# A change to a kernel

A Trainium2 kernel in raw Bass. Each change is traced through the code before it is run; then its result is given, and at the end why.

## The inputs

From the reference program:

~~~python
kernel_name = 'mk_vit_tower_d1_tok_img768_r4_33a39f'
~~~

The reference program's inputs, by name, type and shape:

~~~text
x: float32 [64, 224, 224, 3]
L0_tok_W: float32 [768, 192]
L0_tok_b: float32 [192]
L0_tok_class_token: float32 [192]
L0_tok_pos_emb: float32 [197, 192]
L0_attn_Wqkv: float32 [192, 576]
L0_attn_bqkv: float32 [576]
L0_attn_Wout: float32 [192, 192]
L0_attn_bout: float32 [192]
L0_ffn_gate_weight: float32 [16, 192]
L0_ffn_Wg: float32 [16, 768, 192]
L0_ffn_Wu: float32 [16, 768, 192]
L0_ffn_Wd: float32 [16, 192, 768]
L0_ffn_Ws_g: float32 [384, 192]
L0_ffn_Ws_u: float32 [384, 192]
L0_ffn_Ws_d: float32 [192, 384]
~~~

## The kernel

This version passes the check below. Parts that the changes do not touch are left out, as marked.

~~~python
from contextlib import ExitStack
import concourse.bass as bass
from concourse import mybir
ALU = mybir.AluOpType
ACT = mybir.ActivationFunctionType
AX = mybir.AxisListType
F32 = mybir.dt.float32
F32R = mybir.dt.float32r
BF16 = mybir.dt.bfloat16
F16 = mybir.dt.float16
I32 = mybir.dt.int32
P = 128
# ... lines 13 to 15 left out
TOK = GRID * GRID + 1
T1 = TOK - P
TILES = ((0, P), (P, T1))
D = 192
KH = D // 2
DPATCH = PATCH * PATCH * 3
KC = DPATCH // P
HEADS = 12
HH = HEADS // 2
# ... lines 25 to 27 left out
DH = D // HEADS
VW = KH + HH
EPS = 1e-5
N = IMAGES * TOK
E = 16
CAP = (N * 2 + E - 1) // E
NBLK = (N + P - 1) // P
NPAD = NBLK * P
CHUNKS = 8
F_EXP = 4 * D
FT = F_EXP // P
F_SH = F_EXP // 2
FS = F_SH // P
# ... lines 41 to 44 left out
assert CAP * CHUNKS == N and CAP == 4 * ST_N
def wait(eng, sem, value):
    if isinstance(value, int) and value <= 0:
        return
    eng.wait_ge(sem, value)
class SharedWeights:
    def __init__(self, nc, ctx):
        def sb(name, shape, dt=F32):
            return ctx.enter_context(nc.sbuf_tensor(name, shape, dt))
        self.raw = sb("w_raw", [P, 2, XT, F_SH])
        self.gu = sb("w_gu", [P, 2, WT, F_SH], F32R)
        self.d_raw = sb("wd_raw", [P, FS, D])
        self.d = sb("w_d", [P, FS, 2, D], F32R)
# ... lines 58 to 61 left out
def stage_a(nc, dram, ws):
    ctx = ExitStack()
    with ctx:
        def sb(name, shape, dt=F32):
            return ctx.enter_context(nc.sbuf_tensor(name, shape, dt))
        def sem(name):
            return ctx.enter_context(nc.semaphore(name))
# ... lines 69 to 75 left out
        bout = sb("bout", [P, D])
# ... lines 77 to 81 left out
        sel_sum = sb("sel_sum", [VW, KH])
        minus_half = sb("minus_half", [P, 2])
        of_head = sb("of_head", [KH, HH])
# ... lines 85 to 101 left out
        vz = [sb(f"vz{u}", [P, 2, HEADS, VW]) for u in range(2)]
# ... lines 103 to 106 left out
        o_raw = [sb(f"o_raw{u}", [VW, 2, TOK]) for u in range(2)]
        rec = sb("rec", [VW, 2, TOK])
# ... lines 109 to 114 left out
        tab = [sb(f"tab{u}", [P, 2, ROW]) for u in range(2)]
        x2T = [sb(f"x2T{u}", [KH, 2, TOK]) for u in range(2)]
        ex = sb("ex", [E, TOK])
        ex1 = sb("ex1", [E, TOK])
        sT = [sb(f"sT{u}", [E, TOK]) for u in range(2)]
        ps_max = [ctx.enter_context(nc.psum_tensor(f"ps_max{i}", [P, 512], F32)) for i in range(3)]
        ps_st = [ctx.enter_context(nc.psum_tensor(f"ps_st{i}", [P, 512], F32)) for i in range(2)]
# ... lines 122 to 127 stand in the diff
        const_dve = sem("const_dve")
        pad_out = sem("pad_out")
        cls_ld = sem("cls_ld")
        passed = sem("passed")
        pat_ld = [sem(f"pat_ld{u}") for u in range(2)]
        tok_ps = sem("tok_ps")
        h_ready = sem("h_ready")
# ... lines 135 to 144 left out
        kl_ready = sem("kl_ready")
# ... lines 146 to 158 left out
        st_ps = sem("st_ps")
        exp_done = sem("exp_done")
        sel_done = sem("sel_done")
        pv_ps = sem("pv_ps")
        pv_used = sem("pv_used")
# ... lines 164 to 174 left out
        x2T_ready = sem("x2T_ready")
# ... lines 176 to 190 left out
        UN = 9
# ... lines 192 to 205 left out
        def wait_apart(eng, s, value):
            wait(eng, s, value)
            if not isinstance(value, int):
# ... lines 209 to 211 left out
        def _(sp):
            for u in range(2):
                sp.dma_start(patches[u][:], dram["patches"][u]).then_inc(pat_ld[u], 16)
            for dst, src in ((w_tok[:], dram["tok_W"].rearrange("(c p) n -> p c n", p=P)),
# ... lines 216 to 218 left out
                             (bv[:], dram["bqkv"][None, 2 * D:3 * D].to_broadcast([P, D])),
                             (bout[:], dram["bout"][None, :].to_broadcast([P, D])),
                             (pos[:, 0, :], dram["pos"][0:P, :]),
                             (pos[0:T1, 1, :], dram["pos"][P:TOK, :]),
                             (tokb[:, 0, :], dram["tok_b"][None, :].to_broadcast([P, D])),
                             (tokb[:, 1, :], dram["tok_b"][None, :].to_broadcast([P, D]))):
# ... lines 225 to 234 left out
            def slot(s, u, a, b, c):
                v = 1 - u
                if b and not (isinstance(s, int) and s + 2 >= IMAGES):
# ... lines 238 to 243 left out
                base = (s - 1) * TOK
                if c:
                    wait_apart(sp, h2_ready, s)
                    sp.dma_start(dram["h2"][bass.ds(base, P), :], h2[v][:, 0, :]).then_inc(h2_out[v], 16)
                    sp.dma_start(dram["h2"][bass.ds(base + P, T1), :], h2[v][0:T1, 1, :]).then_inc(h2_out[v], 16)
                if a:
                    wait_apart(sp, st_ps, UN * s)
# ... lines 251 to 257 left out
                    wait_apart(sp, kl_ready, s + 2)
# ... lines 259 to 263 left out
                if c:
                    wait_apart(sp, x2T_ready, s)
                    sp.dma_start(dram["x2T"].rearrange("(k p) n -> p k n", p=KH)[:, :, bass.ds(base, TOK)], x2T[v][:])\
# ... lines 267 to 270 left out
                if c:
                    wait_apart(sp, sT_ready, s)
                    sp.dma_start(dram["sT"][:, bass.ds(base, TOK)], sT[v][:]).then_inc(sT_out[v], 16)
                    wait_apart(sp, tab_x, s)
                    wait_apart(sp, sc_ready, s)
                    sp.dma_start(dram["tab"][bass.ds(base, P), :], tab[v][:, 0, :]).then_inc(tab_out[v], 16)
                    sp.dma_start(dram["tab"][bass.ds(base + P, T1), :], tab[v][0:T1, 1, :]).then_inc(tab_out[v], 16)
# ... lines 278 to 285 left out
        def _(pool):
            made = [0]
            def made_one(ins):
                made[0] += 1
                ins.then_inc(const_pool, 1)
                pool.wait_ge(const_pool, made[0])
            for t, val in ((ident, 0.0), (minus_half, -0.5), (mv1, 0.0), (of_head, 1.0)):
                made_one(pool.memset(t[:], val))
            made_one(pool.affine_select(out=ident[:], in_=ident[:], compare_op=ALU.not_equal, fill=1.0, base=0,
                                        pattern=[[-1, P]], channel_multiplier=1))
            made_one(pool.affine_select(out=of_head[:], in_=of_head[:], compare_op=ALU.is_ge, fill=0.0, base=0,
                                        pattern=[[-DH, HH]], channel_multiplier=1))
            made_one(pool.affine_select(out=of_head[:], in_=of_head[:], compare_op=ALU.is_ge, fill=0.0,
                                        base=DH - 1, pattern=[[DH, HH]], channel_multiplier=-1))
            assert made[0] == CONST_EARLY
            for t, val in ((sel_sum, 0.0), (mask0, 0.0), (pad_scores, -1.0), (mv2, 0.0), (rec, 0.0),
                           (vz[0], 0.0), (vz[1], 0.0)):
                made_one(pool.memset(t[:], val))
            for u in range(2):
                made_one(pool.memset(q_rows[u][:].bitcast(F32), 0.0))
                made_one(pool.memset(k_rows[u][:].bitcast(F32), 1.0))
            made_one(pool.affine_select(out=sel_sum[:].rearrange("p (j d) -> p j d", j=HH),
                                        in_=sel_sum[:].rearrange("p (j d) -> p j d", j=HH),
                                        compare_op=ALU.not_equal, fill=1.0, base=-KH,
                                        pattern=[[-1, HH], [0, DH]], channel_multiplier=1))
            made_one(pool.affine_select(out=mask0[:], in_=mask0[:], compare_op=ALU.is_ge, fill=BIG, base=0,
                                        pattern=[[0, 2], [-1, P]], channel_multiplier=1))
            for u in range(2):
                ones = vz[u][:, :, :, KH:VW].rearrange("p t (a j) c -> p (t a) j c", a=2)
                made_one(pool.affine_select(out=ones, in_=ones, compare_op=ALU.not_equal, fill=1.0, base=0,
                                            pattern=[[0, 4], [1, HH], [-1, HH]], channel_multiplier=0))
            made_one(pool.tensor_copy(ident_bf[:], ident[:]))
            assert made[0] == CONST_POOL, made[0]
            pool.wait_ge(const_ld, 16 * CONST_LOADS)
            def slot(s, u, a, b, c):
                v = 1 - u
                if a:
                    wait(pool, var1_s, s + 2)
                    pool.tensor_tensor(rstd1[:], var1[:], minus_half[:], ALU.pow).then_inc(rstd1_s, 1)
                if b:
                    wait(pool, h_ready, s + 1)
                    wait(pool, h2_ready, s - 1)
                    bo = bout[:, None, :].to_broadcast([P, 2, D])
                    pool.tensor_tensor(h_res[u][:, 0, :], h[u][:, 0, :], bout[:], ALU.add)
                    pool.tensor_tensor(h_res[u][0:T1, 1, :], h[u][0:T1, 1, :], bout[0:T1, :], ALU.add)\
                        .then_inc(hres_ready, 1)
                if c:
                    wait(pool, var2_s, s)
                    pool.tensor_tensor(rstd2[:], var2[:], minus_half[:], ALU.pow).then_inc(rstd2_s, 1)
                if b:
                    for unit in range(UN):
                        g, part = divmod(unit, 3)
                        wait_apart(pool, exp_done, UN * s + unit + 1)
                        if part < 2:
                            hd = 4 * g + 2 * part
                            x = pt0[u][:, hd:hd + 2, 0:P]
# ... lines 342 to 345 left out
                        pool.affine_select(out=x, in_=x, compare_op=ALU.is_ge, fill=0.0, base=0,
                                           pattern=[[0, n], [1, w]], channel_multiplier=-1).then_inc(sel_done, 1)
# ... lines 348 to 352 left out
        def _(act):
            act.wait_ge(const_ld, 16 * CONST_LOADS)
            def slot(s, u, a, b, c):
                v = 1 - u
                def exps(g):
                    if g == 0:
                        wait(act, pv_ps, 2 * (s - 1))
                    for part in range(3):
                        unit = 3 * g + part
                        bank = st_banks[part]
                        wait(act, st_ps, UN * s + unit + 1)
                        if part < 2:
                            hd = 4 * g + 2 * part
                            act.activation(pt0[u][:, hd:hd + 2, :],
                                           bank[:, 0:2 * TP].rearrange("p (j t) -> p j t", j=2)[:, :, 0:TOK], ACT.Exp,
                                           scale=DH ** -0.5).then_inc(exp_done, 1)
                        else:
                            act.activation(pt1[u][0:T1, 4 * g:4 * g + 4, :],
                                           bank[0:T1, :].rearrange("p (j t) -> p j t", j=4)[:, :, P - 1 - T1:P - 1],
                                           ACT.Exp, scale=DH ** -0.5).then_inc(exp_done, 1)
                if a:
                    wait(act, xnT_ps, s + 2)
                    wait(act, v_ps, s)
                    act.activation(xnT[v][:], ps7[0:KH, 0:ST_N].rearrange("p (a t) -> p a t", a=2), ACT.Copy)\
                        .then_inc(xnT_ready, 1)
                if b:
                    wait(act, mT_ps, s + 1)
                    if not isinstance(s, int) or s >= 2:
                        wait(act, mrow_ld[u], (s - u) * 8)
                    act.activation(mT[u][:], ps_max[0][0:HEADS, 0:TOK], ACT.Copy, scale=-1.0).then_inc(mT_ready, 1)
                if a:
                    wait(act, q_ps, s + 2)
                    if not isinstance(s, int) or s >= 1:
# ... lines 386 to 391 left out
                    for half in range(2):
                        last = act.activation(k_h[v][:, half, :], ps7[0:KH, half * TOK:(half + 1) * TOK],
# ... lines 394 to 398 left out
                if c:
                    wait(act, x2T_ps, s)
                    if not isinstance(s, int) or s >= 3:
                        wait(act, x2T_out[v], (s - 1 - v) * 8)
                    act.activation(x2T[v][:], ps7[0:KH, 0:ST_N].rearrange("p (a t) -> p a t", a=2), ACT.Copy)\
                        .then_inc(x2T_ready, 1)
                if a:
                    if isinstance(s, int) and s == -1:
                        act.wait_ge(const_pool, CONST_POOL)
                    wait(act, k_ready, s + 2)
                    for j in range(PP):
                        last = act.activation(k_rows[v][0:32, :, j, 0:TOK], k_h[v][32 * j:32 * (j + 1)].bitcast(F32),
                                              ACT.Copy)
                    last.then_inc(krows_ready, 1)
                if b:
                    exps(2)
                def raw(half):
# ... lines 416 to 422 stand in the diff
                if c:
                    wait(act, lg_ps, s)
                    wait(act, ex1_s, s - 1)
                    act.activation(ex[:], ps5[0:E, 0:TOK], ACT.Exp, scale=-1.0).then_inc(lg_used, 1)
                if b:
                    raw(1)
                if c:
                    wait(act, sT_ps, s)
                    if not isinstance(s, int) or s >= 3:
                        wait(act, tab_out[v], (s - 1 - v) * 16)
                    for t, (_, n) in enumerate(TILES):
                        last = act.activation(tab[v][0:n, t, SC0:ROW], ps6[0:n, t * E:(t + 1) * E], ACT.Copy)
                    last.then_inc(sc_ready, 1)
            def split_weights():
                act.wait_ge(ws.loaded, 48)
                act.activation(ws.gu[:, :, 0:XT, :], ws.raw[:], ACT.Copy).then_inc(ws.high, 1)
                act.activation(ws.d[:, :, 0, :], ws.d_raw[:], ACT.Copy).then_inc(ws.high, 1)
            slots(act, slot, split_weights)
        @block.vector
        def _(dve):
# ... lines 443 to 463 left out
            def slot(s, u, a, b, c):
                v = 1 - u
                def reciprocals(half, i, w):
                    wait(dve, pv_used, 2 * i + half + 1)
                    if half == 0:
                        wait(dve, bc_ps, i)
                    last = vec.reciprocal(rec[KH:VW, half, :], o_raw[w][KH:VW, half, :])
                    if half == 1:
                        last.then_inc(rec_ready, 1)
                def maxima(lo, hi):
                    for m in range(lo, hi):
# ... lines 475 to 479 left out
                        vec.tensor_reduce(mx[0:n, t, 2 * pair:2 * pair + 2],
                                          ps_max[m % 3][0:n, 0:2 * TP].rearrange("p (j t) -> p j t", j=2)[:, :, 0:keys],
# ... lines 482 to 497 left out
                if c:
                    wait(dve, bc_ps, s)
                    wait(dve, wo_ps, s - 2)
                    vec.tensor_tensor(oT[v][:], o_raw[v][0:KH, :, :],
# ... lines 502 to 520 left out
                if c:
                    wait(dve, wo_ps, s)
                    if not isinstance(s, int) or s >= 3:
# ... lines 524 to 543 left out
                if c:
                    wait(dve, rstd2_s, s)
                    if not isinstance(s, int) or s >= 3:
# ... lines 547 to 551 left out
                if a:
                    low_part(k_l, k_h, ps7, bk, k_ready, kl_ready)
                    if isinstance(s, int) and s == -1:
                        dve.wait_ge(const_pool, CONST_POOL)
                    wait(dve, st_ps, UN * s)
# ... lines 557 to 564 left out
                    for t, (_, n) in enumerate(TILES):
                        for half in range(2):
                            dst = vz[v][0:n, t, half * HH:(half + 1) * HH, :].rearrange("p j c -> p (j c)")
                            dst = bass.AP(tensor=dst.tensor, offset=dst.offset,
                                          ap=[list(dst.ap[0]), [VW + DH, HH], [1, DH]])
                            col = t * D + half * KH
                            last = vec.tensor_tensor(dst, ps5[0:n, col:col + KH].rearrange("p (j d) -> p j d", j=HH),
                                                    bv[0:n, half * KH:(half + 1) * KH]
                                                    .rearrange("p (j d) -> p j d", j=HH), ALU.add)
                    last.then_inc(v_ready, 1)
                if c:
# ... lines 576 to 582 left out
                    if not isinstance(s, int) or s >= 3:
# ... lines 584 to 594 left out
        def _(pe):
# ... lines 596 to 604 left out
            def slot(s, u, a, b, c):
                v = 1 - u
                def embed(lo, hi):
                    for i in range(lo, hi):
                        t, k = divmod(i, KC)
                        t0, n = TILES[t]
                        if i == 0:
                            wait(pe, pat_ld[v], (s + 1 - v) * 8 + 16)
                            if isinstance(s, int) and s <= 1:
# ... lines 614 to 616 left out
                        last = mm(ps5[0:n, t * D:(t + 1) * D], patches[v][:, k, t0:t0 + n], w_tok[:, k, :],
                                  start=k == 0, stop=k == KC - 1)
                    if hi == 2 * KC:
                        last.then_inc(tok_ps, 1)
                def masked(m):
                    pair, t = divmod(m, 2)
                    half, j = divmod(pair, PP)
# ... lines 624 to 629 stand in the diff
                    mm(bank[0:n, 0:2 * TP].rearrange("p (j t) -> p j t", j=2)[:, :, t0:t0 + n], ident_bf[0:n, 0:n],
                       mask0[0:n, :, 0:n], start=False, stop=True).then_inc(mx_ps, 1)
                def sums():
                    wait(pe, rec_ready, s)
                    if isinstance(s, int) and s == 1:
                        wait(pe, ql_ready, s + 1)
                    else:
# ... lines 637 to 652 left out
                if isinstance(s, int) and s == 0:
# ... lines 654 to 657 left out
                for m in range(MX):
                    if b:
                        masked(m)
                    if a and m < 6:
                        embed(EMBED[m], EMBED[m + 1])
                    if c and m == 6:
                        sums()
                    if c and m in (8, 10):
# ... lines 666 to 675 stand in the diff
                    for t, (t0, n) in enumerate(TILES):
                        last = nc.tensor.transpose(ps_max[0][0:HEADS, t0:t0 + n], mx[0:n, t, :], ident[0:n, 0:n])
                    last.then_inc(mT_ps, 1)
                def project(which, bank, done):
                    for half in range(2):
                        for k in range(2):
                            col = which * D + half * KH
                            last = mm(bank[0:KH, half * TOK:(half + 1) * TOK], w_qkv[:, k, col:col + KH],
                                      xnT[v][:, k, :], start=k == 0, stop=k == 1)
                    last.then_inc(done, 1)
                def scores(g):
                    if g == 0:
                        wait(pe, mrow_ld[u], (s - u) * 8 + 16)
                        wait(pe, pv_used, 2 * s)
                    for part in range(3):
                        unit = 3 * g + part
                        bank = st_banks[part]
                        wait(pe, exp_done, UN * s + unit - 2)
                        if part < 2:
                            half, j = divmod(2 * g + part, PP)
                            last = mm(bank[:, 0:2 * TP], k_rows[u][:, half, j, 0:P], q_rows[u][:, half, j, :, :],
                                      start=True, stop=True)
                        else:
                            for i in range(2):
                                half, j = divmod(2 * g + i, PP)
                                last = mm(bank[0:T1, i * 2 * P:(i + 1) * 2 * P], k_rows[u][:, half, j, P:TOK],
                                          q_rows[u][:, half, j, :, TP - P:TP], start=i == 0, stop=i == 1)
                        last.then_inc(st_ps, 1)
                if a:
# ... lines 705 to 710 left out
                    project(1, ps7, k_ps)
# ... lines 712 to 720 left out
                            last = mm(ps5[0:n, t * D:(t + 1) * D], xnT[v][:, k, t0:t0 + n], w_qkv[:, k, 2 * D:3 * D],
                                      start=k == 0, stop=k == 1)
                    last.then_inc(v_ps, 1)
                if b:
                    scores(1)
                if c:
                    wait(pe, xn2_ready, s)
# ... lines 728 to 752 stand in the diff
                    if a:
                        wait(pe, v_ready, s + 2)
                    else:
                        wait(pe, h2_ready, s)
                    for k in range(2):
                        last = mm(ps5[0:E, 0:TOK], w_gate[:, k, :], x2T[v][:, k, :], start=k == 0, stop=k == 1)
                    last.then_inc(lg_ps, 1)
# ... lines 760 to 772 left out
CH = ST_N
SH_CHUNKS = N // CH
STEPS = 32
GT = (CAP + P - 1) // P
LAST = CAP - (GT - 1) * P
IDX_GROUPS = ((0, 3), (3, 6), (6, 9), (9, 12), (12, GT))
assert SH_CHUNKS == 2 * E and STEPS == 4 * (SH_CHUNKS // 4)
# ... lines 780 to 785 left out
def stage_s(nc, dram, idx_all, ws):
    ctx = ExitStack()
    with ctx:
        def sb(name, shape, dt=F32):
            return ctx.enter_context(nc.sbuf_tensor(name, shape, dt))
        def sem(name):
            return ctx.enter_context(nc.semaphore(name))
# ... lines 793 to 798 left out
        hidh = [sb(f"hidh{u}", [P, FS, CH], F32R) for u in range(2)]
        hidl = [sb(f"hidl{u}", [P, FS, CH], F32R) for u in range(2)]
        os_ = [sb(f"os{u}", [P, 4, D]) for u in range(2)]
        s1 = sb("s1", [P, CAP])
        hits = sb("hits", [P, CAP], BF16)
# ... lines 804 to 813 left out
        keep_run = sb("keep_run", [NBLK, E * P])
# ... lines 815 to 817 left out
        before = sb("before", [NBLK, 2 * E])
# ... lines 819 to 821 left out
        earlier = sb("earlier", [NBLK, NBLK])
        ones = sb("ones", [NBLK, NBLK])
        rank = sb("rank", [NBLK, E, P + 1], F16)
        slot_no = sb("slot_no", [NBLK, CAP], F16)
        ge = sb("ge", [NBLK, CAP], F16)
        onehot = sb("onehot", [NBLK, CAP], F16)
        jcol = sb("jcol", [P, GT])
# ... lines 829 to 833 left out
        ps_d = [ctx.enter_context(nc.psum_tensor(f"ps_d{i}", [P, 512], F32)) for i in range(2)]
        ps_i = [ctx.enter_context(nc.psum_tensor(f"ps_i{i}", [P, 512], F32)) for i in range(2)]
        wld = sem("wld")
        s_ld = sem("s_ld")
        cst = sem("cst")
# ... lines 839 to 847 left out
        hl_ready = sem("hl_ready")
# ... lines 849 to 860 left out
        thr_ld = sem("thr_ld")
        rk = sem("rk")
        rk_ps = sem("rk_ps")
        oh_ge = sem("oh_ge")
        oh_s = sem("oh_s")
        ix_ps = sem("ix_ps")
        ix_used = sem("ix_used")
# ... lines 868 to 873 stand in the diff
            if not isinstance(value, int):
                eng.sem_inc(passed, 1)
        def chunks(eng, chunk, middle):
            half = SH_CHUNKS // 2
            for lo_c, hi_c, second in ((0, half, False), (half, SH_CHUNKS, True)):
                start = lo_c
                if not second:
                    for c in range(2):
                        chunk(c, c % 2, False)
                    start = lo_c + 2
                stop = hi_c - 2 if second else hi_c
                with eng.Fori(0, (stop - start) // 2) as it:
                    for u in range(2):
                        chunk(it * 2 + (start + u), (start + u) % 2, second)
                if second:
                    for c in range(hi_c - 2, hi_c):
                        chunk(c, c % 2, True)
                else:
                    middle()
        block = ctx.enter_context(nc.Block())
        @block.sync
        def _(sp):
# ... lines 896 to 912 left out
            def chunk(c, u, second):
                more = not (isinstance(c, int) and c + 1 >= SH_CHUNKS)
                if not (isinstance(c, int) and c + 2 >= SH_CHUNKS):
                    wait_apart(sp, xl_ready, c + 1)
                    load_x(c + 2, u)
                if not (isinstance(c, int) and c == 0):
# ... lines 919 to 928 left out
            def middle():
                sp.wait_ge(thr_s, STEPS)
                sp.dma_start(dram["thr"], thr[0:P:CHUNKS, :].bitcast(F32)).then_inc(thr_st, 16)
                sp.wait_ge(thr_st, 16)
                sp.dma_start(thr_b[:], dram["thr"].rearrange("e one -> one e").to_broadcast([NBLK, E]))\
                    .then_inc(thr_ld, 16)
            chunks(sp, chunk, middle)
            for i in range(2):
                store(SH_CHUNKS - 1, 1, i)
            for u in range(2):
                sp.wait_ge(os_out[u], 64 * SH_CHUNKS // 2)
        @block.gpsimd
        def _(pool):
            made = [0]
            def made_one(ins):
                made[0] += 1
                ins.then_inc(cst, 1)
                pool.wait_ge(cst, made[0])
            made_one(pool.memset(same_expert[:], 1.0))
            v = same_expert[:].rearrange("p (e c) -> p e c", e=E)
            made_one(pool.affine_select(out=v, in_=v, compare_op=ALU.is_ge, fill=0.0, base=0,
                                        pattern=[[-CHUNKS, E], [0, CHUNKS]], channel_multiplier=1))
            made_one(pool.affine_select(out=v, in_=v, compare_op=ALU.is_ge, fill=0.0, base=CHUNKS - 1,
                                        pattern=[[CHUNKS, E], [0, CHUNKS]], channel_multiplier=-1))
            made_one(pool.memset(ones[:], 1.0))
# ... lines 954 to 971 stand in the diff
                    pool.wait_ge(xl_ready, 1)
                elif not isinstance(c, int) or c > 1:
                    wait(pool, hl_ready, FS * (c - 1))
                pool.tensor_tensor(xs[u][W64:P, 1, :], xr[u][W64:P, 1, :], xs[u][W64:P, 1, :].bitcast(F32),
                                   ALU.subtract).then_inc(x1_ready, 1)
                wait(pool, x1_ready, c + 1)
                pool.tensor_tensor(xs[u][:, 2, :], xr[u][:, 2, :], xs[u][:, 2, :].bitcast(F32), ALU.subtract)\
                    .then_inc(xl_ready, 1)
            def low(c, u, f):
                wait(pool, hh_ready, FS * c + f + 1)
                pool.tensor_tensor(hidl[u][:, f, :], prod[(u + f) % 2][:], hidh[u][:, f, :].bitcast(F32),
                                   ALU.subtract).then_inc(hl_ready, 1)
            split_x(0, 0)
            def chunk(c, u, second):
                if not (isinstance(c, int) and c + 1 >= SH_CHUNKS):
# ... lines 987 to 993 stand in the diff
                wait(act, xs_ld[u], (c - u) * 32 + 64)
                wait(act, g_ps, FS * (c - 1))
                act.activation(xs[u][:], xr[u][:], ACT.Copy).then_inc(xh_ready, 1)
            def silu(c, u, f):
                wait(act, g_ps, FS * c + f + 1)
                wait(act, prod_ready, FS * c + f - 1)
                act.activation(sg[(u + f) % 2][:], ps_g[(u + f) % 2][:, 0:CH], ACT.Silu).then_inc(sg_ready, 1)
            def high(c, u, f):
                wait(act, prod_ready, FS * c + f + 1)
                if f == 0:
                    wait(act, dn_ps, 4 * (c - 1))
                act.activation(hidh[u][:, f, :], prod[(u + f) % 2][:], ACT.Copy).then_inc(hh_ready, 1)
            high_x(0, 0)
            def chunk(c, u, second):
                if not (isinstance(c, int) and c + 1 >= SH_CHUNKS):
# ... lines 1009 to 1015 left out
            chunks(act, chunk, lambda: None)
        @block.vector
        def _(dve):
            vec = nc.vector
            vec.memset(thr[:], 0).then_inc(thr_init, 1)
            vec.memset(bitf[:], float(1 << 30)).then_inc(thr_init, 1)
            dve.wait_ge(thr_init, 2)
# ... lines 1023 to 1029 stand in the diff
                vec.tensor_tensor(cand[:], thr[:], biti[:], ALU.bitwise_or).then_inc(cand_s, 1)
                wait(dve, cand_s, k + 1)
                vec.tensor_scalar(hits[:], s1[:], cand[:].bitcast(F32), None, ALU.is_ge, ALU.add,
                                  accum_out=cnt[:]).then_inc(cnt_s, 1)
            def settle(k):
                wait(dve, cnt_ps, k + 1)
                vec.tensor_scalar(inc[:], ps_i[0][:, 0:1], CAP - 0.5, bitf[:], ALU.is_ge, ALU.mult)\
                    .then_inc(inc_s, 1)
# ... lines 1038 to 1043 left out
            def product(c, u, f):
                wait(dve, sg_ready, FS * c + f + 1)
                wait(dve, hl_ready, FS * c + f - 1)
                vec.tensor_tensor(prod[(u + f) % 2][:], sg[(u + f) % 2][:], ps_u[(u + f) % 2][:, 0:CH], ALU.mult)\
                    .then_inc(prod_ready, 1)
            def outputs(c, u, i):
                for t in range(2 * i, 2 * i + 2):
                    n = TILES[t % 2][1]
                    wait(dve, dn_ps, 4 * c + t + 1)
                    if t == 0:
                        wait(dve, hs_ld[u], (c - u) * 32 + 64)
                        if not isinstance(c, int) or c >= 2:
# ... lines 1056 to 1058 left out
            def make_list(j):
                wait(dve, ix_ps, NG * j)
                wait(dve, list_s, j)
                vec.tensor_scalar(ge[:], slot_no[:], lo[:, bass.ds(j, 1)], None, ALU.is_ge).then_inc(oh_ge, 1)
                wait(dve, oh_ge, j + 1)
                vec.scalar_tensor_tensor(onehot[:], slot_no[:], hi[:, bass.ds(j, 1)], ge[:], ALU.is_lt, ALU.mult)\
                    .then_inc(oh_s, 1)
            def take(j, u, g):
                t0, t1 = IDX_GROUPS[g]
                wait(dve, ix_ps, NG * j + g + 1)
                bank = ps_i[(u + g) % 2]
                for t in range(t0, t1):
                    n, c0 = rows_of(t), (t - t0) * (P + 1)
                    vec.tensor_scalar(junk[0:n, t, :], bank[0:n, c0:c0 + P], jcol[0:n, t:t + 1], None, ALU.is_le,
                                      ALU.add, accum_out=bcol[0:n, t:t + 1])
                n = rows_of(t1 - 1)
                vec.tensor_copy(acol[0:n, t0:t1],
                                bank[0:n, 0:(t1 - t0) * (P + 1)].rearrange("p (t b) -> p t b", b=P + 1)[:, :, P])\
                    .then_inc(ix_used, 1)
            def write_list(j):
                wait(dve, ix_used, NG * (j + 1) + 1)
                vec.scalar_tensor_tensor(idx_all[:, bass.ds(j * GT, GT)], acol[:], float(P), bcol[:], ALU.mult,
                                         ALU.add).then_inc(list_s, 1)
            def chunk(c, u, second):
                has_out = not (isinstance(c, int) and c == 0)
# ... lines 1084 to 1108 left out
                        outputs(c - 1, 1 - u, 1)
                    settle(2 * c + 1)
                    halve(2 * c + 1)
            def middle():
                n = [0]
                def step(ins):
                    n[0] += 1
                    ins.then_inc(rk, 1)
# ... lines 1117 to 1122 stand in the diff
                for run, op, o in ((g_run, ALU.is_gt, 0), (e_run, ALU.is_equal, E)):
                    step(vec.tensor_tensor(m3, s2[:], per_block, op))
                    step(vec.tensor_tensor_scan(run[:], keep_run[:], mask[:], 0.0, ALU.mult, ALU.add))
                    step(vec.tensor_copy(tots[:, o:o + E], run[:].rearrange("p (e b) -> p e b", e=E)[:, :, P - 1]))
                dve.wait_ge(rk_ps, 1)
                step(vec.tensor_copy(before[:], ps_i[1][0:NBLK, 0:2 * E]))
                step(vec.tensor_scalar(need[:], ps_i[1][0:NBLK, 2 * E:3 * E], -1.0, float(CAP), ALU.mult, ALU.add))
                step(vec.tensor_tensor(lo[:], before[:, E:2 * E], need[:], ALU.min))
                step(vec.tensor_tensor(lo[:], lo[:], before[:, 0:E], ALU.add))
                g3 = g_run[:].rearrange("p (e b) -> p e b", e=E)
                e3 = e_run[:].rearrange("p (e b) -> p e b", e=E)
                step(vec.tensor_tensor(g3, g3, before[:, 0:E, None].to_broadcast([NBLK, E, P]), ALU.add))
                step(vec.tensor_tensor(e3, e3, before[:, E:2 * E, None].to_broadcast([NBLK, E, P]), ALU.add))
                step(vec.tensor_tensor(e3, e3, need[:, :, None].to_broadcast([NBLK, E, P]), ALU.min))
                step(vec.tensor_tensor(rank[:, :, 0:P], g3, e3, ALU.add))
                step(vec.tensor_copy(hi[:], rank[:, :, P - 1]))
                step(vec.memset(bcol[:], 0.0))
                vec.memset(acol[:], 0.0).then_inc(ix_used, 1)
                dve.wait_ge(ix_used, 1)
            chunks(dve, chunk, middle)
            for i in range(2):
                outputs(SH_CHUNKS - 1, 1, i)
        @block.tensor
        def _(pe):
# ... lines 1147 to 1153 stand in the diff
                wait(pe, prod_ready, FS * c + f - 1)
                for m, bank in ((0, ps_g), (1, ps_u)):
                    for wt, xt in PASSES:
                        last = mm(bank[(u + f) % 2][:, 0:CH], w_gu[:, m, wt, f * P:(f + 1) * P], xs[u][:, xt, :],
                                  start=wt == 0, stop=wt == WT - 1)
                last.then_inc(g_ps, 1)
            def down(c, u, i):
                for t in range(2 * i, 2 * i + 2):
                    t0, n = TILES[t % 2]
                    cols = slice(i * TOK + t0, i * TOK + t0 + n)
                    wait(pe, hl_ready, FS * c + FS)
                    wait(pe, os_ready, 4 * c + t - 1)
                    for k in range(FS):
                        for i_, (hid, part) in enumerate(((hidh, 0), (hidh, 1), (hidl, 0))):
                            last = mm(ps_d[t % 2][0:n, 0:D], hid[u][:, k, cols], w_d[:, k, part, :],
                                      start=k == 0 and i_ == 0, stop=k == FS - 1 and i_ == 2)
# ... lines 1170 to 1173 left out
            def lists(j, u, g):
# ... lines 1175 to 1178 left out
                for t in range(t0, t1):
                    n, c0 = rows_of(t), (t - t0) * (P + 1)
                    last = mm(ps_i[(u + g) % 2][0:n, c0:c0 + P + 1], onehot[:, t * P:t * P + n],
                              rank[:, bass.ds(j, 1), :].rearrange("p e b -> p (e b)"), start=True, stop=True)
                last.then_inc(ix_ps, 1)
            def chunk(c, u, second):
                has_out = not (isinstance(c, int) and c == 0)
# ... lines 1186 to 1205 left out
            def middle():
                pe.wait_ge(rk, 6)
                mm(ps_i[1][0:NBLK, 0:2 * E], earlier[:], tots[:], start=True, stop=True)
                mm(ps_i[1][0:NBLK, 2 * E:4 * E], ones[:], tots[:], start=True, stop=True).then_inc(rk_ps, 1)
                pe.wait_ge(rk, 16)
            chunks(pe, chunk, middle)
            for i in range(2):
                down(SH_CHUNKS - 1, 1, i)
def stage_e(nc, dram, idx_all):
    ctx = ExitStack()
    with ctx:
        def sb(name, shape, dt=F32):
            return ctx.enter_context(nc.sbuf_tensor(name, shape, dt))
        def sem(name):
            return ctx.enter_context(nc.semaphore(name))
        CT = 3
        CHN = GT // CT
        FIRST = [c * CT * P for c in range(CHN)] + [CAP]
        CMAX = CAP - FIRST[CHN - 1]
# ... lines 1225 to 1231 left out
        xT = [sb(f"xT{u}", [P, XT, CAP], F32R) for u in range(2)]
# ... lines 1233 to 1244 left out
        ps_d = [ctx.enter_context(nc.psum_tensor(f"eps_d{i}", [P, 512], F32)) for i in range(2)]
        ps_t = [ctx.enter_context(nc.psum_tensor(f"eps_t{i}", [P, 512], F32)) for i in range(2)]
        cst = sem("e_cst")
# ... lines 1248 to 1265 left out
        hl_ready = sem("ehl_ready")
# ... lines 1267 to 1270 left out
        def wait_apart(eng, s, value):
            wait(eng, s, value)
            if not isinstance(value, int):
                eng.sem_inc(passed, 1)
        def order():
# ... lines 1276 to 1291 left out
            assert turn == GT and nxt == GT
# ... lines 1293 to 1296 left out
        def is_first(e, c, f):
            return isinstance(e, int) and e == 0 and c == 0 and f == 0
# ... lines 1299 to 1327 left out
        def _(pool):
            made = [0]
            def made_one(ins):
                made[0] += 1
                ins.then_inc(cst, 1)
                pool.wait_ge(cst, made[0])
            made_one(pool.memset(ident[:], 0.0))
            made_one(pool.affine_select(out=ident[:], in_=ident[:], compare_op=ALU.not_equal, fill=1.0, base=0,
                                        pattern=[[-1, P]], channel_multiplier=1))
            made_one(pool.memset(xg[0][:, GT - 1, :], 0.0))
            made_one(pool.memset(xg[1][:, GT - 1, :], 0.0))
# ... lines 1339 to 1348 left out
            def scatter(e, u, t):
                if t == 0:
                    wait(pool, idxs_ready, e + 1)
                    if not isinstance(e, int) or e >= 1:
# ... lines 1353 to 1371 left out
            def expert(e, u, more, more2):
                last_down = None
                for kind, c, t in order():
                    if kind == "gu" and c == 0 and not (isinstance(e, int) and e == 0) and t == 0:
# ... lines 1376 to 1383 left out
                    elif kind == "dn" and not (isinstance(e, int) and e == 0):
                        last_down = (e - 1, 1 - u, t)
                    elif kind == "ga" and more2:
                        gather(e + 2, u, t)
                    elif kind == "wd" and more:
# ... lines 1389 to 1395 left out
        def _(act):
            def high_x(e, u, t):
                wait(act, tr_ps, GT * e + t + 1)
                n = rows_of(t)
                act.activation(xT[u][:, :, t * P:t * P + n],
                               ps_t[(u + t) % 2][:, 0:XT * P].rearrange("p (k t) -> p k t", k=XT)[:, :, 0:n],
                               ACT.Copy).then_inc(xh_ready, 1)
            def high_d(e, u):
                wait(act, d_ld, 16 * (e + 1))
                wait(act, dn_ps, GT * (e - 1))
                act.activation(w_d[u][:, :, 0, :], wd_raw[:], ACT.Copy).then_inc(dh_ready, 1)
            def high(back, e, c, f):
                n = UNITS * (e - back) + FT * c + f
                wait(act, prod_ready, n + 1)
                act.activation(hidh[c % 2][:, f, 0:size(c)], prod[f % 2][:, 0:size(c)], ACT.Copy)\
                    .then_inc(hh_ready, 1)
            def low_y(e, u, t):
# ... lines 1413 to 1417 left out
                act.activation(y_low[(u + t) % 2][0:n, :], ps_d[(u + t) % 2][0:n, D:2 * D], ACT.Copy,
# ... lines 1419 to 1422 left out
            def expert(e, u, more, more2):
                for kind, c, t in order():
# ... lines 1425 to 1433 left out
                    elif kind == "dn" and c == 0:
                        low_y(e, u, t)
                    elif kind == "dn" and not (isinstance(e, int) and e == 0):
                        low_y(e - 1, 1 - u, t)
                    elif kind == "tr" and more:
                        high_x(e + 1, 1 - u, t)
                    elif kind == "wd" and more:
# ... lines 1441 to 1446 left out
        def _(dve):
            vec = nc.vector
            def copy_g(e, u):
                if not isinstance(e, int) or e >= 2:
                    wait_apart(dve, gathered[u], (e - u) * (16 * GT // 2))
                vec.tensor_copy(idx_g[u][:], idx_all[:, bass.ds(e * GT, GT)]).then_inc(idxg_ready, 1)
# ... lines 1453 to 1470 left out
            def product(e, c, f):
                wait(dve, sg_ready, UNITS * e + FT * c + f + 1)
                wait(dve, hl_ready, UNITS * e + FT * c + f - 1)
                vec.tensor_tensor(prod[f % 2][:, 0:size(c)], sg[f % 2][:, 0:size(c)], ps_u[f % 2][:, 0:size(c)],
                                  ALU.mult).then_inc(prod_ready, 1)
            def low(back, e, c, f):
                wait(dve, hh_ready, UNITS * (e - back) + FT * c + f + 1)
                vec.tensor_tensor(hidl[c % 2][:, f, 0:size(c)], prod[f % 2][:, 0:size(c)],
                                  hidh[c % 2][:, f, 0:size(c)].bitcast(F32), ALU.subtract).then_inc(hl_ready, 1)
            def scaled(e, u, t):
                n = rows_of(t)
                if t == 0:
                    wait(dve, score_ready, e + 1)
                    if not isinstance(e, int) or e >= 1:
# ... lines 1485 to 1496 left out
            dve.wait_ge(cst, 4)
# ... lines 1498 to 1500 left out
            def expert(e, u, more, more2):
                for kind, c, t in order():
                    if kind == "gu":
                        n = UNITS * e + FT * c + t
                        if c == 0 and t == 0 and not (isinstance(e, int) and e == 0):
# ... lines 1506 to 1512 left out
                        if (c, t) == (0, 4):
                            if more2:
                                copy_g(e + 2, u)
                            if not isinstance(e, int) or e >= 2:
                                wait_apart(dve, scattered[u], (e - u) * (16 * GT // 2))
                            vec.tensor_copy(idx_s[u][:], idx_all[:, bass.ds(e * GT, GT)]).then_inc(idxs_ready, 1)
                    elif kind == "dn" and c == 0:
                        scaled(e, u, t)
                    elif kind == "dn" and not (isinstance(e, int) and e == 0):
                        scaled(e - 1, 1 - u, t)
                    elif kind == "tr" and more:
# ... lines 1524 to 1531 left out
        def _(pe):
            mm = nc.tensor.matmul
            pe.wait_ge(cst, 4)
# ... lines 1535 to 1543 left out
            def down(e, u, t):
                c = min(t // CT, CHN - 1)
                wait(pe, hl_ready, UNITS * e + FT * (c + 1))
# ... lines 1547 to 1551 left out
                bank = ps_d[(u + t) % 2]
                for k in range(FT):
                    mm(bank[0:n, 0:2 * D], hidh[c % 2][:, k, cols], w_d[u][:, k].rearrange("p h n -> p (h n)"),
                       start=k == 0, stop=False)
                    last = mm(bank[0:n, 0:D], hidl[c % 2][:, k, cols], w_d[u][:, k, 0, :],
# ... lines 1557 to 1560 left out
            def expert(e, u, more, more2):
                for kind, c, t in order():
                    if kind == "gu":
# ... lines 1564 to 1569 left out
                        for m, bank in ((0, ps_g), (1, ps_u)):
                            for wt, xt in PASSES:
                                last = mm(bank[t % 2][:, 0:size(c)], w_gu[:, m, wt, t * P:(t + 1) * P],
                                          xT[u][:, xt, FIRST[c]:FIRST[c + 1]], start=wt == 0, stop=wt == WT - 1)
                        last.then_inc(gu_ps, 1)
                    elif kind == "dn" and c == 0:
                        down(e, u, t)
                    elif kind == "dn" and not (isinstance(e, int) and e == 0):
                        down(e - 1, 1 - u, t)
                    elif kind == "tr" and more:
# ... lines 1580 to 1584 left out
def program(nc, dram):
    with nc.sbuf_tensor("idx_all", [P, E * GT], I32) as idx_all:
        with ExitStack() as ctx:
            ws = SharedWeights(nc, ctx)
            stage_a(nc, dram, ws)
            stage_s(nc, dram, idx_all, ws)
        stage_e(nc, dram, idx_all)
def layouts(i):
# ... lines 1593 to 1600 left out
    return {
# ... lines 1602 to 1604 left out
        "Wout": a["L0_attn_Wout"], "bout": a["L0_attn_bout"], "gateT": a["L0_ffn_gate_weight"].T,
# ... lines 1606 to 1608 left out
        "WsdT": a["L0_ffn_Ws_d"].reshape(D, FS, P).transpose(2, 1, 0),
# ... lines 1610 to 1625 left out
~~~

## The check

Each version is built for the chip and then run in the instruction-level simulator with its race detector on. The run must end, and the outputs must be finite and agree with the reference within bounds. A version can fail by a data race, a semaphore race, a deadlock, NaN or inf, wrong values, a read of memory that it has not written, or a refusal by the build. The simulator fills memory that was never written with NaN and refuses most reads of bytes that still belong to an earlier tile.

## Change 1, to the kernel above

~~~diff
--- before.py
+++ after.py
@@ -122,6 +122,7 @@
         ps5 = ctx.enter_context(nc.psum_tensor("ps5", [P, 512], F32))
         ps6 = ctx.enter_context(nc.psum_tensor("ps6", [P, 512], F32))
         ps7 = ctx.enter_context(nc.psum_tensor("ps7", [P, 512], F32))
+        pv_banks = (ps_max[1], ps_st[0])
         st_banks = (ps_st[0], ps_st[1], ps_max[2])
         const_ld = sem("const_ld")
         const_pool = sem("const_pool")
@@ -416,7 +417,7 @@
                     wait(act, pv_ps, 2 * s + half + 1)
                     if half == 0:
                         wait(act, oT_ready, s - 1)
-                    act.activation(o_raw[u][:, half, :], (ps7, ps_st[0])[half][0:VW, 0:TOK], ACT.Copy)\
+                    act.activation(o_raw[u][:, half, :], pv_banks[half][0:VW, 0:TOK], ACT.Copy)\
                         .then_inc(pv_used, 1)
                 if b:
                     raw(0)
@@ -624,6 +625,8 @@
                     t0, n = TILES[t]
                     bank = ps_max[m % 3]
                     wait(pe, mx_red, MX * s + m - 2)
+                    if m == 1:
+                        wait(pe, pv_used, 2 * s - 1)
                     for head in range(2):
                         mm(bank[0:n, head * TP:(head + 1) * TP], q_rows[u][0:KH, half, j, head, t0:t0 + n],
                            k_rows[u][0:KH, half, j, :], start=head == 0, stop=False)
@@ -666,10 +669,10 @@
                         out_projection((m - 8) // 2)
                 if a:
                     wait(pe, xn_ready, s + 2)
-                    if c:
-                        wait(pe, pv_used, 2 * s - 1)
+                    if isinstance(s, int) and s < 2:
+                        wait(pe, kl_ready, s + 1)
                     else:
-                        wait(pe, kl_ready, s + 1)
+                        wait(pe, x2T_ready, s - 1)
                     transposes(ps7, xn, TILES).then_inc(xnT_ps, 1)
                 if b:
                     wait(pe, mx_red, MX * (s + 1))
@@ -728,25 +731,22 @@
                     if a:
                         wait(pe, kl_ready, s + 2)
                     else:
-                        wait(pe, pv_used, 2 * s - 1)
+                        wait(pe, x2T_ready, s - 1)
                     transposes(ps7, tab[v], TILES).then_inc(x2T_ps, 1)
                 if b:
                     scores(2)
                 def weighted(half):
-                    wait(pe, sel_done, UN * s + (6 if half == 0 else UN))
-                    bank = (ps7, ps_st[0])[half]
+                    bank = pv_banks[half]
                     for j in range(HH):
                         hd = half * HH + j
+                        if j == 0 or hd % 4 == 0:
+                            wait(pe, sel_done, UN * s + 3 * (hd // 4 + 1))
                         mm(bank[0:VW, 0:TOK], vz[u][:, 0, hd, :], pt0[u][:, hd, :], start=j == 0, stop=False)
                         last = mm(bank[0:VW, P:TOK], vz[u][0:T1, 1, hd, :], pt1[u][0:T1, hd, :],
                                   start=False, stop=j == HH - 1)
                     last.then_inc(pv_ps, 1)
                 if b:
                     wait(pe, v_ready, s + 1)
-                    if c:
-                        wait(pe, x2T_ready, s)
-                    else:
-                        wait(pe, kl_ready, s + 2)
                     weighted(0)
                 if c:
                     wait(pe, x2T_ready, s)
@@ -868,6 +868,7 @@
         list_s = sem("list_s")
         passed = sem("passed_s")
         CST = 12
+        CST_EARLY = 6
         NG = len(IDX_GROUPS)
         def wait_apart(eng, s, value):
             wait(eng, s, value)
@@ -954,18 +955,7 @@
             made_one(pool.memset(earlier[:], 1.0))
             made_one(pool.affine_select(out=earlier[:], in_=earlier[:], compare_op=ALU.is_gt, fill=0.0, base=0,
                                         pattern=[[1, NBLK]], channel_multiplier=-1))
-            made_one(pool.memset(keep_run[:], 1.0))
-            k = keep_run[:].rearrange("p (e b) -> p e b", e=E)
-            made_one(pool.affine_select(out=k, in_=k, compare_op=ALU.not_equal, fill=0.0, base=0,
-                                        pattern=[[0, E], [1, P]], channel_multiplier=0))
-            made_one(pool.iota(rank[:, :, P:P + 1], pattern=[[0, E], [0, 1]], base=0, channel_multiplier=1,
-                               allow_small_or_imprecise_dtypes=True))
-            made_one(pool.iota(slot_no[:], pattern=[[1, CAP]], base=0, channel_multiplier=0,
-                               allow_small_or_imprecise_dtypes=True))
-            made_one(pool.iota(jcol[:], pattern=[[P, GT]], base=0, channel_multiplier=1,
-                               allow_small_or_imprecise_dtypes=True))
-            made_one(pool.memset(idx_all[:], 0))
-            assert made[0] == CST
+            assert made[0] == CST_EARLY
             def split_x(c, u):
                 wait(pool, xh_ready, c + 1)
                 if isinstance(c, int) and c == 1:
@@ -987,7 +977,21 @@
                     split_x(c + 1, 1 - u)
                 for f in range(FS):
                     low(c, u, f)
-            chunks(pool, chunk, lambda: None)
+            def middle():
+                wait(pool, hl_ready, FS * SH_CHUNKS // 2)
+                made_one(pool.memset(keep_run[:], 1.0))
+                k = keep_run[:].rearrange("p (e b) -> p e b", e=E)
+                made_one(pool.affine_select(out=k, in_=k, compare_op=ALU.not_equal, fill=0.0, base=0,
+                                            pattern=[[0, E], [1, P]], channel_multiplier=0))
+                made_one(pool.iota(rank[:, :, P:P + 1], pattern=[[0, E], [0, 1]], base=0, channel_multiplier=1,
+                                   allow_small_or_imprecise_dtypes=True))
+                made_one(pool.iota(slot_no[:], pattern=[[1, CAP]], base=0, channel_multiplier=0,
+                                   allow_small_or_imprecise_dtypes=True))
+                made_one(pool.iota(jcol[:], pattern=[[P, GT]], base=0, channel_multiplier=1,
+                                   allow_small_or_imprecise_dtypes=True))
+                made_one(pool.memset(idx_all[:], 0))
+                assert made[0] == CST
+            chunks(pool, chunk, middle)
         @block.scalar
         def _(act):
             def high_x(c, u):
@@ -1023,7 +1027,6 @@
             vec.tensor_copy(biti[:], bitf[:]).then_inc(bit_s, 1)
             dve.wait_ge(bit_s, 1)
             dve.wait_ge(s_ld, 16 * E)
-            dve.wait_ge(cst, CST)
             def count(k):
                 wait(dve, thr_s, k)
                 wait(dve, bit_s, k + 1)
@@ -1117,6 +1120,7 @@
                     dve.wait_ge(rk, n[0])
                 s2v = s2[:].rearrange("p e b -> p (e b)")
                 dve.wait_ge(wld, 16)
+                dve.wait_ge(cst, CST)
                 dve.wait_ge(thr_ld, 16)
                 per_block = thr_b[:, :, None].to_broadcast([NBLK, E, P])
                 m3 = mask[:].rearrange("p (e b) -> p e b", e=E)
@@ -1147,7 +1151,7 @@
             mm = nc.tensor.matmul
             pe.wait_ge(ws.gu_low, 1)
             pe.wait_ge(ws.d_low, 1)
-            pe.wait_ge(cst, CST)
+            pe.wait_ge(cst, CST_EARLY)
             def hidden(c, u, f):
                 if f == 0:
                     wait(pe, xl_ready, c + 1)
~~~

### Trace

1. The hunks in diff order.
 - `pv_banks = (ps_max[1], ps_st[0])` is a new tuple over existing banks.
 - ACT `raw(half)` reads `pv_banks[half]` instead of `(ps7, ps_st[0])[half]`.
 - PE `masked` gains `wait(pe, pv_used, 2 * s - 1)` at `m == 1`.
 - PE's wait before the `xn` transposes into `ps7` changes from `pv_used`/`kl_ready` to `kl_ready`/`x2T_ready`.
 - PE's wait before the `tab` transposes changes, in the branch without `a`, to `x2T_ready, s - 1`.
 - `weighted` loses its one `sel_done` wait and gets several inside the head loop; the `x2T_ready`/`kl_ready` waits before `weighted(0)` go.
 - `stage_s`: `CST_EARLY = 6`; six Pool constants move into a Pool `middle()`; DVE's `wait_ge(cst, CST)` moves into its `middle`; PE waits for `CST_EARLY`.

2. Half 0 in `ps_max[1]`. The bank is used by `masked(m)` for m % 3 == 1. With two tiles, `PP` pairs and the calls at m of 8 and 10, `MX` appears to be 12, so the last use is m = 10. Could `weighted(0)` overwrite maxima not yet reduced? Before it, in the same PE slot, `wait(pe, mx_red, MX * (s + 1))` stands ahead of the `mT` transposes, so every reduction of slot s is over. The `mT` transposes write only `ps_max[0]`. Closed.

3. The opposite direction: slot s+1 refills `ps_max[1]` at m = 1. Each slot's `raw` adds two to `pv_used`, so `raw(0)` of slot s brings it to 2s+1. The new wait in slot s+1 asks for 2(s+1)-1 = 2s+1. At s = 0 the value is -1 and is skipped. In slot 1 it is 1, in slot 10 it is 19. ACT reaches `raw(0)` in its earlier slot, whose `oT_ready, s - 1` depends on `sums` already issued, so there is no cycle. Closed.

4. `ps7` before the `xn` transposes. Its users are now `xn`, K and `tab`. Slot -1 asks for `kl_ready` 0, slot 0 for 1, slot 1 for 2; slot s itself produces s+2, so these are the previous slot's K reads. Slot 2 asks for `x2T_ready` 1, produced in slot 1. A middle slot 10 asks for 9, produced in slot 9. The `tab` transposes of that earlier slot came after `wait(pe, kl_ready, s + 2)`, so K is covered in turn. In the tail without `a`, `x2T_ready, s - 1` covers the previous `tab` result. Whether `sums` or `out_projection` touch `ps7` is in left-out lines.

5. The new `sel_done` waits. Unit = 3g + part, so group g is complete at 3(g+1).
 - Half 0: hd = 0 waits UN·s+3; hd = 4 waits UN·s+6; heads 4 and 5 are in group 1. Right for `pt0`, `pt1`.
 - Half 1: hd = 6 (j = 0) waits 3·(6//4+1) = 6; hd = 8 waits 9; heads 6 and 7 belong to group 1, heads 8 to 11 to group 2. Right for the operands.
 So the SBUF reads are covered. The output bank remains to be asked about.

6. The output bank of `weighted(1)` is `ps_st[0]`, which is also `st_banks[0]`. In `scores(2)`, part 0 is unit 6 and writes `bank = st_banks[0]`, i.e. `ps_st[0]`. ACT reads it in `exps(2)`: `act.activation(pt0[u][:, hd:hd + 2, :], bank[:, 0:2 * TP]...)`, which raises `exp_done` to UN·s+7. Pool's selection then raises `sel_done` to UN·s+7. The removed line `wait(pe, sel_done, UN * s + (6 if half == 0 else UN))` held half 1 until UN·s+9, and so put that read before the first matmul. Which wait does this now?

7. Trace slot 0, where b holds and c does not. PE's `scores(2)` waits for `exp_done` at 6-2 = 4, 7-2 = 5 and 8-2 = 6: the reads of units 3, 4 and 5. Then `v_ready` 1, and `weighted(0)` waits `sel_done` 3 and 6. Then half 1 at hd = 6 waits `sel_done` 6, already met, and issues a `start=True` matmul into `ps_st[0][0:VW, 0:TOK]`. The matmuls of heads 6 and 7 follow before hd = 8 asks for 9. None of these requires `exp_done` 7. Matmul order on PE orders unit 6's write before the new write, but says nothing about ACT's read.

8. Could something else order it? The c part between the halves waits `x2T_ready, s`, which ACT raises before `exps(2)`, and `v_ready, s + 2` or `h2_ready, s` from DVE. In slot 0 the c part is absent. The second call of `weighted` stands in left-out lines 760 to 772, which the diff does not alter; a wait there for the read of unit 6 would have been superfluous before. `raw(0)` follows `exps(2)` on ACT, but no printed PE wait for `pv_used` at 2s+1 stands before half 1; the next is in slot s+1. The call sites of `reciprocals` are left out, so a chain through DVE in later slots cannot be excluded, yet it could not help slot 0 unless PE waited on it.

9. What follows. The same bytes of one bank are read by ACT and written by PE without an order. The Trainium skill's PSUM page says a TensorE write and a ScalarE read of one bank and quadrant at once raise a collision, with no arbitration. Twelve matmuls of `weighted(0)` lie between, so the read will commonly be over in time; that is timing, not an order. If it were late, the exponentials would also be wrong.

10. `stage_s` constants. The first six are `same_expert` with two selections, `ones`, `earlier` with one selection: `made[0]` is 6. PE reads `same_expert`, `earlier` and `ones`, all within `CST_EARLY`. `keep_run`, `slot_no`, `jcol`, `rank`'s last column and `idx_all` are used from DVE's `middle` on, after `wait_ge(cst, CST)`; PE's use of `rank` follows `pe.wait_ge(rk, 16)`, which DVE raises after that wait. Pool's `hl_ready` target FS·16 counts its own chunks 0 to 15, already issued. No cycle, and `cst` keeps a single incrementing engine.

11. Weighing. The moves in `stage_s`, the `ps7` waits and `ps_max[1]` hold. The first fault expected is the unordered pair on `ps_st[0]`: ACT's read of unit 6 against the first matmul of `weighted(1)`, in the first slot with b. The forecast is a data race; the doubt is a left-out wait before the second call, or a detector that credits the timing.

Verdict before the run: it fails with a data race (chance of passing: 23 in 100).

### Result

The version failed with a data race.

~~~text
PsumBankConflict: PSUM bank conflict (core 0): PE WRITE(ps_st0) and the earlier Activation READ(ps_st0) both use PSUM bank 3, partitions 0-31, and nothing orders them: the earlier instruction is Activation instruction #24 and engine PE is only synchronized with Activation instructions through #20.
Prior Instruction I-808 : ACT Activation wait:S[st_ps]>=7 out=[dt.float32@pt0_0_set+1576:[[2364, 128], [1, 394]]] in=[dt.float32@ps_st0_set:[[512, 128], [198, 2], [1, 197]], 0, 0.25, 0] func=ActivationFunctionType.Exp  update:S[exp_done]++1
Current Instruction I-2252 :  PE Matmult wait:S[sel_done]>=6 out=[dt.float32@ps_st0_set:[[512, 102], [1, 197]]] in=[dt.float32@pt0_0_set+1182:[[2364, 128], [1, 197]], dt.float32@vz0_set+612:[[2448, 128], [1, 102]]] start_tensor_calc=True stop_tensor_calc=False tile_size=(128, 128) tile_position=(0, 0) 
~~~

## Trying a fix

Steps 6 and 7 found it: the message's Activation READ, waiting for `st_ps` 7, is slot 0's unit 6 exponential; the PE WRITE, waiting for `sel_done` 6, is head 6 of `weighted(1)`. A repair can make that write wait for `exp_done` at `UN * s + 7`.

~~~diff
--- before.py
+++ after.py
@@ -738,4 +738,6 @@
                 def weighted(half):
                     bank = pv_banks[half]
+                    if half == 1:
+                        wait(pe, exp_done, UN * s + 7)
                     for j in range(HH):
                         hd = half * HH + j
~~~

The new wait puts ACT's read of unit 6 before the first matmul of half 1 in every slot with b. Its producer waits for `st_ps` at `UN * s + 7`, already issued by `scores(2)`, and nothing ahead of it on ACT waits for half 1 of the same slot, so no cycle arises, and later increments come from ACT in order. `ps_max[1]`, the next slot's reuse of `ps_st[0]` and the stage_s counts recount correctly. The remaining risk is a left-out user of `ps7`, or a fault later than the first stop. Chance of passing: 84 in 100.

The patched version passed the check.

The run confirms that `exp_done` at `UN * s + 7` orders the write of half 1 behind the read of unit 6; the patched version was not run on a chip. It cures the fault with just that order, and heads 6 and 7 still need no selection of group 2. It gives up no part of the change, only the unordered overlap. No hunk was tested alone, and the forecast's `ps7` risk concerned left-out lines.

## Why change 1 failed

When a wait is loosened, every hazard that the old one covered and that remains must still be ordered, by that wait or in another way: the operands read and the bank overwritten. The check's rule, from its message, is that two engines using one PSUM bank and quadrant need an order between them. Before the change, the single wait gave half 1 `sel_done` UN·s+9, and Pool's selection of unit 6 comes after ACT's read of the bank, so the operand wait protected the bank too.

On a chip, the Trainium skill's PSUM page says a TensorE write and a ScalarE read overlapping in one bank and quadrant raise an error and spoil the read. Whether the two overlap here, with 12 matmuls between, was not run.

The trace in hindsight. The forecast was right, and steps 6 and 7 decided it.

Step 8 left open a wait in the left-out second call of `weighted`, and step 11 a detector crediting timing; the result closes both for slot 0. Step 9's "will commonly be over in time" is a guess about timing. Step 2's `MX` of 12 and step 4's remark on `sums` and `out_projection` rested on left-out lines. The patched version's pass is consistent with both, on the simulator only.

To carry over. When a wait is loosened to the operands a matmul needs, recount it for the output bank too: every earlier access to that PSUM bank and quadrant by another engine must still be ordered before the matmul, by a remaining wait or a chain of waits.
